# Pool-side layer-norm scale and shift factors in the pipelined FFN–attention–FFN kernel: order of the small vector operations and the constant they use

A Trainium2 kernel in raw Bass, reviewed for correctness before it was run.

## The reference

~~~python
import numpy as np
import jax
import jax.numpy as jnp
def _softmax(x, axis=-1):
    return jax.nn.softmax(x, axis=axis)
def _gelu(x):
    return jax.nn.gelu(x, approximate=True)
def _silu(x):
    return jax.nn.silu(x)
def _sigmoid(x):
    return jax.nn.sigmoid(x)
def _layernorm(x, axis=-1, eps=1e-05):
    m = jnp.mean(x, axis=axis, keepdims=True)
    v = jnp.var(x, axis=axis, keepdims=True)
    return (x - m) / jnp.sqrt(v + eps)
def _scatter_add(tgt, idx, src, axis=0):
    return tgt.at[idx].add(src)
def _segment_sum(src, seg, n):
    return jax.ops.segment_sum(src, seg, n)
kernel_name = 'mk_macaron_d1_jaxref_r4_042ac3'
def setup_inputs(seed: int=0):
    np.random.seed(seed)
    _w = jnp.asarray
    def _L0_attn_setup():
        import jax, jax.numpy as jnp
        import numpy as np
        D = 256
        H = 16
        HKV = 4
        HD = D // H
        L = 64
        EPS = 1e-06
        LN_EPS = 1e-05
        B, S = (2, 256)
        def _feat(x):
            return jax.nn.elu(x) + 1.0
        key = jax.random.key(seed)
        ks = jax.random.split(key, 8)
        w = lambda k, shape: jax.random.normal(k, shape, jnp.float32) * 0.02
        return {'x': jax.random.normal(ks[0], (B, S, D), jnp.float32), 'Wq': w(ks[1], (D, D)), 'bq': jnp.zeros((D,), jnp.float32), 'Wk': w(ks[2], (D, HKV * HD)), 'bk': jnp.zeros((HKV * HD,), jnp.float32), 'Wv': w(ks[3], (D, HKV * HD)), 'bv': jnp.zeros((HKV * HD,), jnp.float32), 'Wc': w(ks[4], (HKV * HD, L)), 'We': w(ks[5], (L, HKV * HD)), 'Wo': w(ks[6], (D, D)), 'bo': jnp.zeros((D,), jnp.float32), 'gamma': jnp.ones((D,), jnp.float32), 'beta': jnp.zeros((D,), jnp.float32)}
    _L0_attn_in = _L0_attn_setup()
    def _L0_ffn_setup():
        import jax, jax.numpy as jnp
        import numpy as np
        DIM = 256
        def _reference_tuple_inner(x, W_r, W_k, W_v, mu_r, mu_k):
            B, T, C = x.shape
            x_prev = jnp.concatenate([jnp.zeros((B, 1, C), x.dtype), x[:, :-1, :]], axis=1)
            xr = mu_r * x + (1.0 - mu_r) * x_prev
            xk = mu_k * x + (1.0 - mu_k) * x_prev
            r = jax.nn.sigmoid(jnp.einsum('btc,dc->btd', xr, W_r))
            k = jnp.einsum('btc,dc->btd', xk, W_k)
            k_act = jnp.square(jax.nn.relu(k))
            out = r * jnp.einsum('btc,dc->btd', k_act, W_v)
            new_state = x[:, -1, :]
            return (out, new_state)
        key = jax.random.key(seed)
        ks = jax.random.split(key, 6)
        B, T, C = (8, 512, DIM)
        x = jax.random.normal(ks[0], (B, T, C), dtype=jnp.float32)
        s = 1.0 / np.sqrt(C)
        W_r = jax.random.uniform(ks[1], (C, C), jnp.float32, -s, s)
        W_k = jax.random.uniform(ks[2], (C, C), jnp.float32, -s, s)
        W_v = jax.random.uniform(ks[3], (C, C), jnp.float32, -s, s)
        mu_r = jax.random.uniform(ks[4], (C,), jnp.float32)
        mu_k = jax.random.uniform(ks[5], (C,), jnp.float32)
        return {'x': x, 'W_r': W_r, 'W_k': W_k, 'W_v': W_v, 'mu_r': mu_r, 'mu_k': mu_k}
    _L0_ffn_in = _L0_ffn_setup()
    _d = {'L0_attn_x': _L0_attn_in['x'], 'L0_attn_Wq': _L0_attn_in['Wq'], 'L0_attn_bq': _L0_attn_in['bq'], 'L0_attn_Wk': _L0_attn_in['Wk'], 'L0_attn_bk': _L0_attn_in['bk'], 'L0_attn_Wv': _L0_attn_in['Wv'], 'L0_attn_bv': _L0_attn_in['bv'], 'L0_attn_Wc': _L0_attn_in['Wc'], 'L0_attn_We': _L0_attn_in['We'], 'L0_attn_Wo': _L0_attn_in['Wo'], 'L0_attn_bo': _L0_attn_in['bo'], 'L0_attn_gamma': _L0_attn_in['gamma'], 'L0_attn_beta': _L0_attn_in['beta'], 'L0_ffn_W_r': _L0_ffn_in['W_r'], 'L0_ffn_W_k': _L0_ffn_in['W_k'], 'L0_ffn_W_v': _L0_ffn_in['W_v'], 'L0_ffn_mu_r': _L0_ffn_in['mu_r'], 'L0_ffn_mu_k': _L0_ffn_in['mu_k']}
    _x0 = _d['L0_attn_x']
    _d['L0_attn_x'] = jax.random.normal(jax.random.fold_in(jax.random.key(seed), 1), (8, 1024, 256), dtype=_x0.dtype)
    del _x0
    return _d
def reference(L0_attn_x, L0_attn_Wq, L0_attn_bq, L0_attn_Wk, L0_attn_bk, L0_attn_Wv, L0_attn_bv, L0_attn_Wc, L0_attn_We, L0_attn_Wo, L0_attn_bo, L0_attn_gamma, L0_attn_beta, L0_ffn_W_r, L0_ffn_W_k, L0_ffn_W_v, L0_ffn_mu_r, L0_ffn_mu_k):
    def _L0_attn_ref(x, Wq, bq, Wk, bk, Wv, bv, Wc, We, Wo, bo, gamma, beta):
        import jax, jax.numpy as jnp
        import numpy as np
        D = 256
        H = 16
        HKV = 4
        HD = D // H
        L = 64
        EPS = 1e-06
        LN_EPS = 1e-05
        B, S = (2, 256)
        def _feat(x):
            return jax.nn.elu(x) + 1.0
        b, s, _ = x.shape
        residual = x
        q = x @ Wq + bq
        k = x @ Wk + bk
        v = x @ Wv + bv
        k = k @ Wc @ We
        v = v @ Wc @ We
        q = q.reshape(b, s, H, HD).transpose(0, 2, 1, 3)
        k = k.reshape(b, s, HKV, HD).transpose(0, 2, 1, 3)
        v = v.reshape(b, s, HKV, HD).transpose(0, 2, 1, 3)
        rep = H // HKV
        k = jnp.repeat(k, rep, axis=1)
        v = jnp.repeat(v, rep, axis=1)
        qf = _feat(q)
        kf = _feat(k)
        kv = jnp.einsum('bhsf,bhsd->bhsfd', kf, v)
        kv_cum = jnp.cumsum(kv, axis=2)
        num = jnp.einsum('bhsf,bhsfd->bhsd', qf, kv_cum)
        den = jnp.einsum('bhsf,bhsf->bhs', qf, jnp.cumsum(kf, axis=2))[..., None] + EPS
        o = num / den
        o = o.transpose(0, 2, 1, 3).reshape(b, s, D)
        o = o @ Wo + bo
        y = residual + o
        mu = jnp.mean(y, axis=-1, keepdims=True)
        var = jnp.var(y, axis=-1, keepdims=True)
        return (y - mu) / jnp.sqrt(var + LN_EPS) * gamma + beta
    def _L0_ffn_ref(x, W_r, W_k, W_v, mu_r, mu_k):
        import jax, jax.numpy as jnp
        import numpy as np
        DIM = 256
        def _reference_tuple_inner(x, W_r, W_k, W_v, mu_r, mu_k):
            B, T, C = x.shape
            x_prev = jnp.concatenate([jnp.zeros((B, 1, C), x.dtype), x[:, :-1, :]], axis=1)
            xr = mu_r * x + (1.0 - mu_r) * x_prev
            xk = mu_k * x + (1.0 - mu_k) * x_prev
            r = jax.nn.sigmoid(jnp.einsum('btc,dc->btd', xr, W_r))
            k = jnp.einsum('btc,dc->btd', xk, W_k)
            k_act = jnp.square(jax.nn.relu(k))
            out = r * jnp.einsum('btc,dc->btd', k_act, W_v)
            new_state = x[:, -1, :]
            return (out, new_state)
        return _reference_tuple_inner(x, W_r, W_k, W_v, mu_r, mu_k)[0]
    x = L0_attn_x
    x = x + 0.5 * _L0_ffn_ref(_layernorm(x, axis=-1), L0_ffn_W_r, L0_ffn_W_k, L0_ffn_W_v, L0_ffn_mu_r, L0_ffn_mu_k)
    x = x + _L0_attn_ref(_layernorm(x, axis=-1), L0_attn_Wq, L0_attn_bq, L0_attn_Wk, L0_attn_bk, L0_attn_Wv, L0_attn_bv, L0_attn_Wc, L0_attn_We, L0_attn_Wo, L0_attn_bo, L0_attn_gamma, L0_attn_beta)
    x = x + 0.5 * _L0_ffn_ref(_layernorm(x, axis=-1), L0_ffn_W_r, L0_ffn_W_k, L0_ffn_W_v, L0_ffn_mu_r, L0_ffn_mu_k)
    return x
_drawn_inputs = setup_inputs
def setup_inputs(seed=0):
    import zlib
    import numpy as np
    out = dict(_drawn_inputs(seed))
    spreads = {'L0_attn_bq': (0.0, 2.0),
     'L0_attn_bk': (0.0, 2.0),
     'L0_attn_bv': (0.0, 0.8),
     'L0_attn_bo': (0.0, 0.53),
     'L0_attn_gamma': (1.0, 0.2),
     'L0_attn_beta': (0.0, 0.1)}
    factors = {'L0_attn_Wq': 8.0,
     'L0_attn_Wk': 8.0,
     'L0_attn_Wv': 8.0,
     'L0_attn_Wc': 8.0,
     'L0_attn_We': 8.0,
     'L0_attn_Wo': 8.0,
     'L0_ffn_W_r': 4.256,
     'L0_ffn_mu_r': 8.0}
    for name, (base, spread) in spreads.items():
        noise = np.random.default_rng([zlib.crc32(name.encode()), seed]).standard_normal(out[name].shape)
        drawn = base * np.exp(spread * noise) if base else spread * noise
        out[name] = jnp.asarray(drawn.astype(out[name].dtype))
    for name, factor in factors.items():
        out[name] = (out[name] * factor).astype(out[name].dtype)
    return out
~~~

## The kernel before

This version failed with a data race:

~~~text
RaceCondition: Single-core race (core 0)
READ(f1_negm) without proper synchronization with prior op WRITE(f1_negm) which is Pool instruction #34, but this READ is only synchronized with Pool instructions through #33.
Prior Instruction I-2872 :  PL TensorScalarPtr out=[dt.float32@f1_negm_set:[[2, 128], [1, 2]]] in=[dt.float32@f1_mv_set:[[4, 128], [2, 2]], -1] op0=AluOpType.mult reverse0=False op1=AluOpType.bypass reverse1=False apply_transpose=False is_tensor_scalar_addr=False is_scalar_tensor_tensor=False is_tensor_tensor_scan=False negate_second_output=False 
Current Instruction I-2874 :  PL TensorTensor wait:S[f1_rstd_done]>=1 out=[dt.float32@f1_nmr_set:[[2, 128], [1, 2]]] in=[dt.float32@f1_negm_set:[[2, 128], [1, 2]], dt.float32@f1_rstd_set:[[2, 128], [1, 2]]] op=AluOpType.mult  update:S[f1_nmr_done]++1
~~~

~~~python
from contextlib import ExitStack
import concourse.bass as bass
from concourse import mybir
F32 = mybir.dt.float32
ALU = mybir.AluOpType
ACT = mybir.ActivationFunctionType
P = 128
EPS_LN = 1e-5
EPS_DEN = 1e-6
def macaron_program(nc, x, Wq, bq, Wk, bk, Wv, bv, Wc, We, Wo, bo, gamma, beta, W_r, W_k, W_v, mu_r, mu_k, out):
    B, S, D = x.shape
    KV = Wk.shape[1]
    HD = 16
    J = KV // HD
    G = D // KV
    C = 32
    NC = P // C
    V1 = HD + 1
    VW = J * V1
    CI = D // P
    NB = B // 2
    NT = S // P
    STEPS = NB * NT
    assert D == CI * P and J * C == P and 2 * KV == P and STEPS % 2 == 0
    ctx = ExitStack()
    with ctx:
        def sb(name, *shape):
            return ctx.enter_context(nc.sbuf_tensor(name, list(shape), F32))
        def sem(name):
            return ctx.enter_context(nc.semaphore(name))
        wr_raw, wk_raw, wv_raw = (sb(f"{n}_raw", P, CI, D) for n in ("wr", "wk", "wv"))
        wrT, wkT, wvT = (sb(f"{n}T", P, CI, D) for n in ("wr", "wk", "wv"))
        wq_raw = sb("wq_raw", P, CI, D)
        wqG = sb("wqG", P, CI, G, KV)
        wo_p = sb("wo_p", P, CI, D)
        kraw, vraw = sb("kraw", P, CI, KV), sb("vraw", P, CI, KV)
        krawT, vrawT = sb("krawT", KV, CI, P), sb("vrawT", KV, CI, P)
        wc_sb, we_sb, wcT, wce = (sb(n, KV, KV) for n in ("wc_sb", "we_sb", "wcT", "wce"))
        wkv = sb("wkv", P, CI, 2 * KV)
        bkc, bvc = sb("bkc", KV, 1), sb("bvc", KV, 1)
        bk1_rep, bv_rep = sb("bk1_rep", P, KV), sb("bv_rep", P, KV)
        bq1 = sb("bq1", P, G)
        bo_rep, gamma_rep, beta_rep = sb("bo_rep", P, D), sb("gamma_rep", P, D), sb("beta_rep", P, D)
        mur, muk = sb("mur", P, CI), sb("muk", P, CI)
        ident = sb("ident", P, P)
        causal = sb("causal", P, C)
        vmask = sb("vmask", P, J, V1)
        smask = sb("smask", P, J, V1)
        kmask = sb("kmask", P, J)
        spread = sb("spread", P, NC, J, C)
        eps_ln, spacer = sb("eps_ln", P, 2), sb("spacer", P, 1)
        neg_half = sb("neg_half", P, 2)
        class Ffn:
            pass
        def ffn_buffers(n):
            f = Ffn()
            f.stats, f.mv = sb(f"{n}_stats", P, 2, 6), sb(f"{n}_mv", P, 2, 2)
            f.veps, f.rstd = sb(f"{n}_veps", P, 2), sb(f"{n}_rstd", P, 2)
            f.negm, f.nmr = sb(f"{n}_negm", P, 2), sb(f"{n}_nmr", P, 2)
            f.h = sb(f"{n}_h", P, 2, D)
            f.hT = sb(f"{n}_hT", P, CI, 2, P + 1)
            f.carry = sb(f"{n}_carry", P, NT + 1, CI, 2)
            f.d = sb(f"{n}_d", P, CI, 2, P)
            f.xk, f.xr = sb(f"{n}_xk", P, CI, 2, P), sb(f"{n}_xr", P, CI, 2, P)
            f.relu, f.ka = sb(f"{n}_relu", P, CI, 2, P), sb(f"{n}_ka", P, CI, 2, P)
            f.th, f.t1 = sb(f"{n}_th", P, 2, D), sb(f"{n}_t1", P, 2, D)
            f.s = {s: sem(f"{n}_{s}_done") for s in
                   ("stats", "mv", "veps", "rstd", "nmr", "h", "hTp", "hT", "edge", "d", "xk", "xr",
                    "kp", "relu", "ka", "rp", "th", "vp", "t1", "y")}
            return f
        f1, f2 = ffn_buffers("f1"), ffn_buffers("f2")
        x_in = sb("x_in", P, 2, 2, D)
        x1 = sb("x1", P, 2, 2, D)
        x2 = sb("x2", P, 2, 2, D)
        x3 = sb("x3", P, 2, 2, D)
        f1.src, f1.dst, f2.src, f2.dst = x_in, x1, x2, x3
        a_stats, a_mv = sb("a_stats", P, 2, 6), sb("a_mv", P, 2, 2)
        a_veps, a_rstd, a_negm, a_nmr = (sb(f"a_{n}", P, 2) for n in ("veps", "rstd", "negm", "nmr"))
        h2 = sb("h2", P, 2, D)
        h2b = sb("h2b", P, 2, 2, D)
        x1b = sb("x1b", P, 2, 2, D)
        h2T = sb("h2T", P, CI, 2, P)
        yk, ek = sb("yk", P, 2, KV), sb("ek", P, 2, KV)
        kf = sb("kf", P, 2, KV)
        vaug = sb("vaug", P, 2, 2, J, V1)
        kfT = sb("kfT", P, P)
        kbd = sb("kbd", P, NC, J, C)
        yq, eq = sb("yq", P, G, P), sb("eq", P, G, P)
        qf = sb("qf", P, 2, G, P)
        vbd = sb("vbd", P, 2, NC, VW)
        am = sb("am", P, 2, NC, G, C)
        sp = sb("sp", P, NC, VW)
        st = sb("st", P, 2, NC, VW)
        st_carry = sb("st_carry", P, NT + 1, VW)
        den, rden = sb("den", P, 2, J * G), sb("rden", P, 2, J * G)
        attn = sb("attn", P, 2, D)
        attnT = sb("attnT", P, CI, 2, P)
        y = sb("y", P, 2, D)
        y_stats, y_mv = sb("y_stats", P, 2, 6), sb("y_mv", P, 2, 2)
        y_veps, y_rstd = sb("y_veps", P, 2), sb("y_rstd", P, 2)
        z = sb("z", P, 2, D)
        def psum(name):
            return ctx.enter_context(nc.psum_tensor(name, [P, 512], F32))
        bank_T, bank_K, bank_R, bank_V, bank_Q, bank_KV, bank_0, bank_1 = (
            psum(n) for n in ("bank_T", "bank_K", "bank_R", "bank_V", "bank_Q", "bank_KV", "bank_0", "bank_1"))
        psT = bank_T[:, :].rearrange("q (c p t) -> q c p t", c=CI, p=2)
        psK = bank_K[:, :].rearrange("q (c n) -> q c n", c=CI)
        psR = bank_R[:, :].rearrange("q (p d) -> q p d", p=2)
        psV = bank_V[:, :].rearrange("q (p d) -> q p d", p=2)
        psQ = bank_Q[:, :].rearrange("q (g t) -> q g t", g=G)
        psKV = bank_KV[:, 0:4 * KV].rearrange("q (p n) -> q p n", p=2)
        psKT = bank_KV[:, 4 * KV:4 * KV + P]
        psS = bank_KV[:, 0:NC * VW].rearrange("q (c n) -> q c n", c=NC)
        psO = [b[:, 0:G * VW].rearrange("q (g j d) -> q g j d", g=G, j=J) for b in (bank_Q, bank_KV)]
        psVB = [b[:, 0:NC * VW].rearrange("q (c n) -> q c n", c=NC) for b in (bank_0, bank_1)]
        psA = [b[:, :].rearrange("q (c g t) -> q c g t", c=NC, g=G) for b in (bank_0, bank_1)]
        psW = bank_0[:, :].rearrange("q (p d) -> q p d", p=2)
        w_loaded = sem("w_loaded")
        x_loaded, stored = [sem("x_loaded0"), sem("x_loaded1")], sem("stored")
        consts = sem("consts")
        mask_step = sem("mask_step")
        setup_pe, setup_dve = sem("setup_pe"), sem("setup_dve")
        A = {n: sem(f"a_{n}_done") for n in (
            "stats", "mv", "veps", "rstd", "nmr", "h", "hTp", "hT", "h2b", "x1b", "kvp", "qp", "yk", "vaug",
            "ek", "kf", "kTp", "kT", "kbd", "yq", "eq", "qf", "vb0p", "vb1p", "vb0", "vb1", "Sp", "sp",
            "st0", "st", "stc", "A0p", "A1p", "A0", "A1", "O0p", "O1p", "den0", "den1", "rden0", "rden1",
            "o0", "o1", "oTp", "oT", "wp", "y", "ystats", "ymv", "yveps", "yrstd", "z", "x2")}
        x_dram = x.rearrange("(p b) (n t) c -> b n t p c", p=2, t=P)
        out_dram = out.rearrange("(p b) (n t) c -> b n t p c", p=2, t=P)
        loads = []
        def row(v):
            return v.rearrange("(a c) -> a c", a=1)
        for dst, src in ((wr_raw, W_r), (wk_raw, W_k), (wv_raw, W_v), (wq_raw, Wq), (kraw, Wk), (vraw, Wv)):
            loads.append((dst[:], src.rearrange("(o q) c -> q o c", q=P)))
        for dst, src in ((wc_sb, Wc), (we_sb, We)):
            loads.append((dst[:], src))
        for g in range(G):
            for j in range(J):
                q0 = (g % 2) * KV + j * HD
                loads.append((wo_p[q0:q0 + HD, g // 2, :], Wo[(j * G + g) * HD:(j * G + g + 1) * HD, :]))
        for dst, src in ((bkc, bk), (bvc, bv)):
            loads.append((dst[:], src.rearrange("(q a) -> q a", a=1)))
        for p in range(2):
            for j in range(J):
                q0 = p * KV + j * HD
                loads.append((bq1[q0:q0 + HD, :],
                              bq.rearrange("(j g f) -> j f g", j=J, g=G)[j]))
        for dst, src in ((bo_rep, bo), (gamma_rep, gamma), (beta_rep, beta)):
            loads.append((dst[:], row(src).broadcast_to([P, D])))
        for dst, src in ((mur, mu_r), (muk, mu_k)):
            loads.append((dst[:], src.rearrange("(c q) -> q c", q=P)))
        W_ALL = 16 * len(loads)
        LAST = STEPS - 1
        def iterations(eng, body):
            for i in (-1, 0, 1, 2, 3):
                body(i, i % 2)
            with eng.Fori(2, STEPS // 2 - 1) as m:
                for u in range(2):
                    body(m * 2 + u, u)
            for i in range(STEPS - 2, STEPS + 3):
                body(i, i % 2)
        def has(k):
            return not isinstance(k, int) or 0 <= k <= LAST
        def upto(k):
            return min(k, LAST) + 1 if isinstance(k, int) else k + 1
        block = ctx.enter_context(nc.Block())
        @block.sync
        def _(sp_eng):
            def load(k, u):
                sp_eng.dma_start(x_in[:, u], x_dram[k // NT, k % NT]).then_inc(x_loaded[u], 16)
            load(0, 0)
            for dst, src in loads:
                sp_eng.dma_start(dst, src, allow_slow_non_contiguous=True).then_inc(w_loaded, 16)
            load(1, 1)
            def body(i, u):
                if has(i) and has(i + 2):
                    sp_eng.wait_ge(f1.s["y"], upto(i))
                    load(i + 2, u)
            for i in (0, 1):
                body(i, i % 2)
            with sp_eng.Fori(1, STEPS // 2 - 1) as m:
                for u in range(2):
                    body(m * 2 + u, u)
        @block.tensor
        def _(pe):
            mm, tr = nc.tensor.matmul, nc.tensor.transpose
            pe.wait_ge(consts, 1)
            pe.wait_ge(w_loaded, W_ALL)
            for raw, bank in ((wr_raw, bank_T), (wk_raw, bank_K), (wv_raw, bank_R)):
                for ci in range(CI):
                    for do in range(CI):
                        last = tr(bank[:, ci * D + do * P:ci * D + (do + 1) * P],
                                  raw[:, do, ci * P:(ci + 1) * P], ident[:])
                last.then_inc(setup_pe, 1)
            for raw, bank in ((kraw, bank_V), (vraw, bank_Q)):
                for ci in range(CI):
                    last = tr(bank[0:KV, ci * P:(ci + 1) * P], raw[:, ci, :], ident[:])
                last.then_inc(setup_pe, 1)
            tr(bank_KV[0:KV, 0:KV], wc_sb[:], ident[0:KV, 0:KV]).then_inc(setup_pe, 1)
            pe.wait_ge(setup_dve, 6)
            mm(bank_0[0:KV, 0:KV], wcT[:], we_sb[:], start=True, stop=True).then_inc(setup_pe, 1)
            pe.wait_ge(setup_dve, 7)
            for ci in range(CI):
                for n, t in enumerate((krawT, vrawT)):
                    o = ci * 2 * KV + n * KV
                    last = mm(bank_1[:, o:o + KV], t[:, ci, :], wce[:], start=True, stop=True)
            last.then_inc(setup_pe, 1)
            for n, b in enumerate((bkc, bvc)):
                last = mm(bank_KV[:, n * KV:(n + 1) * KV], b[:].broadcast_to([KV, P]), wce[:],
                          start=True, stop=True)
            last.then_inc(setup_pe, 1)
            pe.wait_ge(setup_dve, 14)
            def ffn_T(f, k, prev_T, prev_count):
                pe.wait_ge(f.s["h"], upto(k))
                if prev_T is not None:
                    pe.wait_ge(prev_T, prev_count)
                for p in range(2):
                    for ci in range(CI):
                        last = tr(psT[:, ci, p, :], f.h[:, p, ci * P:(ci + 1) * P], ident[:])
                last.then_inc(f.s["hTp"], 1)
            def ffn_K(f, k, bank_user, bank_count):
                pe.wait_ge(f.s["xk"], upto(k))
                if bank_user is not None:
                    pe.wait_ge(bank_user, bank_count)
                for co in range(CI):
                    for ci in range(CI):
                        last = mm(psK[:, co, :], wkT[:, ci, co * P:(co + 1) * P],
                                  f.xk[:, ci].rearrange("q p t -> q (p t)"), start=ci == 0, stop=ci == CI - 1)
                last.then_inc(f.s["kp"], 1)
            def ffn_R(f, k, bank_user, bank_count):
                pe.wait_ge(f.s["xr"], upto(k))
                if bank_user is not None:
                    pe.wait_ge(bank_user, bank_count)
                for p in range(2):
                    for ci in range(CI):
                        last = mm(psR[:, p, :], f.xr[:, ci, p, :], wrT[:, ci, :], start=ci == 0, stop=ci == CI - 1)
                last.then_inc(f.s["rp"], 1)
            def ffn_V(f, k, bank_user, bank_count):
                pe.wait_ge(f.s["ka"], upto(k))
                if bank_user is not None:
                    pe.wait_ge(bank_user, bank_count)
                for p in range(2):
                    for ci in range(CI):
                        last = mm(psV[:, p, :], f.ka[:, ci, p, :], wvT[:, ci, :], start=ci == 0, stop=ci == CI - 1)
                last.then_inc(f.s["vp"], 1)
            def body(i, u):
                a, b, c = i, i - 1, i - 2
                if has(b):
                    pe.wait_ge(A["h"], upto(b))
                    pe.wait_ge(f1.s["hT"], upto(b + 1))
                    for p in range(2):
                        for ci in range(CI):
                            last = tr(psT[:, ci, p, :], h2[:, p, ci * P:(ci + 1) * P], ident[:])
                    last.then_inc(A["hTp"], 1)
                if has(a):
                    ffn_K(f1, a, *((f2.s["relu"], upto(a - 3)) if has(a - 3) else (None, 0)))
                if has(b):
                    pe.wait_ge(A["hT"], upto(b))
                    if has(b - 1):
                        pe.wait_ge(A["o1"], upto(b - 1))
                    for p in range(2):
                        for ci in range(CI):
                            last = mm(psKV[:, p, :], h2T[:, ci, p, :], wkv[:, ci, :], start=ci == 0, stop=ci == CI - 1)
                    last.then_inc(A["kvp"], 1)
                    if has(b - 1):
                        pe.wait_ge(A["o0"], upto(b - 1))
                    for g in range(G):
                        for ci in range(CI):
                            for p in range(2):
                                last = mm(psQ[p * KV:(p + 1) * KV, g, :], wqG[:, ci, g, :], h2T[:, ci, p, :],
                                          start=ci == 0, stop=ci == CI - 1)
                    last.then_inc(A["qp"], 1)
                if has(a):
                    ffn_R(f1, a, *((f2.s["th"], upto(a - 3)) if has(a - 3) else (None, 0)))
                if has(b):
                    pe.wait_ge(A["kf"], upto(b))
                    tr(psKT, kf[:].rearrange("q p n -> q (p n)"), ident[:]).then_inc(A["kTp"], 1)
                    for p, bank_free in ((0, "y"), (1, "A1")):
                        pe.wait_ge(A["vaug"], upto(b))
                        if has(b - 1):
                            pe.wait_ge(A[bank_free], upto(b - 1))
                        for n in range(NC):
                            last = mm(psVB[p][:, n, :],
                                      spread[:, n].rearrange("q j s -> q (j s)"),
                                      vaug[:, 1 - u, p].rearrange("q j d -> q (j d)"), start=True, stop=True)
                        last.then_inc(A[f"vb{p}p"], 1)
                if has(c):
                    ffn_T(f2, c, A["hT"], upto(c + 1))
                if has(b):
                    pe.wait_ge(A["kT"], upto(b))
                    for n in range(NC):
                        for p in range(2):
                            last = mm(psS[p * KV:(p + 1) * KV, n, :], kf[0:(n + 1) * C, p, :],
                                      vaug[0:(n + 1) * C, 1 - u, p].rearrange("q j d -> q (j d)"),
                                      start=True, stop=True)
                    last.then_inc(A["Sp"], 1)
                if has(a):
                    ffn_V(f1, a, *((f2.s["t1"], upto(a - 3)) if has(a - 3) else (None, 0)))
                if has(b):
                    for p in range(2):
                        pe.wait_ge(A["qf"], upto(b))
                        pe.wait_ge(A["kbd"], upto(b))
                        pe.wait_ge(A[f"vb{p}"], upto(b))
                        for n in range(NC):
                            last = mm(psA[p][:, n].rearrange("q g t -> q (g t)"),
                                      kbd[p * KV:(p + 1) * KV, n].rearrange("q j s -> q (j s)"),
                                      qf[p * KV:(p + 1) * KV, 1 - u, :, n * C:(n + 1) * C], start=True, stop=True)
                        last.then_inc(A[f"A{p}p"], 1)
                if has(c):
                    ffn_K(f2, c, f1.s["relu"], upto(c + 2))
                def attend(p):
                    pe.wait_ge(A[f"A{p}"], upto(b))
                    pe.wait_ge(A["st"], upto(b))
                    for g in range(G):
                        for n in range(NC):
                            mm(psO[p][n * C:(n + 1) * C, g].rearrange("q j d -> q (j d)"), am[:, p, n, g, :],
                               vbd[:, p, n, :], start=g == 0, stop=False, skip_group_check=True,
                               tile_position=(0, n * C))
                    for g in range(G):
                        for n in range(NC):
                            last = mm(psO[p][n * C:(n + 1) * C, g].rearrange("q j d -> q (j d)"),
                                      qf[p * KV:(p + 1) * KV, 1 - u, g, n * C:(n + 1) * C],
                                      st[p * KV:(p + 1) * KV, 1 - u, n, :], start=False, stop=g == G - 1,
                                      skip_group_check=True, tile_position=(p * KV, n * C))
                    last.then_inc(A[f"O{p}p"], 1)
                if has(b):
                    attend(0)
                if has(c):
                    ffn_R(f2, c, f1.s["th"], upto(c + 2))
                if has(b):
                    attend(1)
                if has(a + 1):
                    ffn_T(f1, a + 1, *((A["oT"], upto(a - 2)) if has(a - 2) else (None, 0)))
                if has(c):
                    ffn_V(f2, c, f1.s["t1"], upto(c + 2))
                if has(b):
                    pe.wait_ge(A["o0"], upto(b))
                    pe.wait_ge(A["o1"], upto(b))
                    pe.wait_ge(f1.s["hT"], upto(b + 2))
                    for p in range(2):
                        for ci in range(CI):
                            last = tr(psT[:, ci, p, :], attn[:, p, ci * P:(ci + 1) * P], ident[:])
                    last.then_inc(A["oTp"], 1)
                    pe.wait_ge(A["oT"], upto(b))
                    for p in range(2):
                        for ci in range(CI):
                            last = mm(psW[:, p, :], attnT[:, ci, p, :], wo_p[:, ci, :], start=ci == 0, stop=ci == CI - 1)
                    last.then_inc(A["wp"], 1)
            iterations(pe, body)
        @block.scalar
        def _(act):
            activation = nc.scalar.activation
            def normalise(s, k, dst, src, rstd, nmr):
                act.wait_ge(s["nmr"], upto(k))
                for p in range(2):
                    last = activation(dst[:, p, :], src[:, p, :], ACT.Identity, bias=nmr[:, p:p + 1],
                                      scale=rstd[:, p:p + 1])
                last.then_inc(s["h"], 1)
            def evacuate_hT(f, k):
                act.wait_ge(f.s["hTp"], upto(k))
                activation(f.hT[:, :, :, 1:], psT, ACT.Copy).then_inc(f.s["hT"], 1)
            def k_activation(f, k):
                act.wait_ge(f.s["kp"], upto(k))
                activation(f.relu[:].rearrange("q c p t -> q (c p t)"), bank_K[:, :], ACT.Relu).then_inc(f.s["relu"], 1)
                act.wait_ge(f.s["relu"], upto(k))
                activation(f.ka[:], f.relu[:], ACT.Square).then_inc(f.s["ka"], 1)
            def r_activation(f, k):
                act.wait_ge(f.s["rp"], upto(k))
                activation(f.th[:], psR, ACT.Tanh, scale=0.5).then_inc(f.s["th"], 1)
            def body(i, u):
                a, b, c = i, i - 1, i - 2
                if has(b):
                    act.wait_ge(A["hTp"], upto(b))
                    activation(h2T[:], psT, ACT.Copy).then_inc(A["hT"], 1)
                if has(a):
                    k_activation(f1, a)
                if has(b):
                    act.wait_ge(A["yk"], upto(b))
                    activation(ek[:], yk[:], ACT.Exp, bias=-1.0).then_inc(A["ek"], 1)
                if has(c):
                    normalise(f2.s, c, f2.h, x2[:, u], f2.rstd, f2.nmr)
                if has(b):
                    act.wait_ge(A["yq"], upto(b))
                    activation(eq[:], yq[:], ACT.Exp, bias=-1.0).then_inc(A["eq"], 1)
                if has(a):
                    r_activation(f1, a)
                if has(b):
                    act.wait_ge(A["kTp"], upto(b))
                    activation(kfT[:], psKT, ACT.Copy).then_inc(A["kT"], 1)
                if has(c):
                    evacuate_hT(f2, c)
                if has(a + 1):
                    normalise(f1.s, a + 1, f1.h, x_in[:, 1 - u], f1.rstd, f1.nmr)
                if has(c):
                    k_activation(f2, c)
                    r_activation(f2, c)
                if has(a):
                    normalise(A, a, h2, x1[:, u], a_rstd, a_nmr)
                if has(a + 1):
                    evacuate_hT(f1, a + 1)
                if has(b):
                    act.wait_ge(A["oTp"], upto(b))
                    activation(attnT[:], psT, ACT.Copy).then_inc(A["oT"], 1)
                if has(c):
                    act.wait_ge(f2.s["y"], upto(c))
                    act.dma_start(out_dram[c // NT, c % NT], x3[:, u]).then_inc(stored, 16)
            iterations(act, body)
            act.wait_ge(stored, 16 * STEPS)
        @block.vector
        def _(dve):
            v = nc.vector
            dve.wait_ge(setup_pe, 1)
            v.tensor_copy(wrT[:].rearrange("q c d -> q (c d)"), bank_T[:, :]).then_inc(setup_dve, 1)
            dve.wait_ge(setup_pe, 2)
            v.tensor_copy(wkT[:].rearrange("q c d -> q (c d)"), bank_K[:, :]).then_inc(setup_dve, 1)
            dve.wait_ge(setup_pe, 3)
            v.tensor_scalar(wvT[:].rearrange("q c d -> q (c d)"), bank_R[:, :], 0.25, None, ALU.mult).then_inc(setup_dve, 1)
            for n, (t, bank) in enumerate(((krawT, bank_V), (vrawT, bank_Q))):
                dve.wait_ge(setup_pe, 4 + n)
                v.tensor_copy(t[:].rearrange("q c d -> q (c d)"), bank[0:KV, 0:CI * P]).then_inc(setup_dve, 1)
            dve.wait_ge(setup_pe, 6)
            v.tensor_copy(wcT[:], bank_KV[0:KV, 0:KV]).then_inc(setup_dve, 1)
            dve.wait_ge(setup_pe, 7)
            v.tensor_copy(wce[:], bank_0[0:KV, 0:KV]).then_inc(setup_dve, 1)
            dve.wait_ge(setup_pe, 8)
            v.tensor_copy(wkv[:].rearrange("q c d -> q (c d)"), bank_1[:, 0:CI * 2 * KV]).then_inc(setup_dve, 1)
            dve.wait_ge(setup_pe, 9)
            v.tensor_scalar(bk1_rep[:], bank_KV[:, 0:KV], 1.0, None, ALU.add).then_inc(setup_dve, 1)
            v.tensor_copy(bv_rep[:], bank_KV[:, KV:2 * KV]).then_inc(setup_dve, 1)
            for ci in range(CI):
                v.tensor_copy(wqG[:, ci], wq_raw[:, ci].rearrange("q (j g f) -> q g j f", j=J, g=G)).then_inc(setup_dve, 1)
            v.tensor_scalar(bq1[:], bq1[:], 1.0, None, ALU.add).then_inc(setup_dve, 1)
            dve.wait_ge(consts, 2)
            v.tensor_copy(spread[:], ident[:].rearrange("q (c s) -> q c s", c=NC).unsqueeze(2)
                          .broadcast_to([P, NC, J, C])).then_inc(setup_dve, 1)
            dve.wait_ge(setup_dve, 14)
            def statistics(src, stats, mv, s, stats_name, mv_name, k):
                for p in range(2):
                    last = v.bn_stats(stats[:, p, :], src[:, p, :])
                last.then_inc(s[stats_name], 1)
                dve.wait_ge(s[stats_name], upto(k))
                v.memset(spacer[:], 0.0)
                for p in range(2):
                    last = v.bn_aggr(mv[:, p, :], stats[:, p, :])
                last.then_inc(s[mv_name], 1)
            def mix(f, k, dst, mu, name):
                for ci in range(CI):
                    last = v.scalar_tensor_tensor(out=dst[:, ci], in0=f.d[:, ci], scalar=mu[:, ci:ci + 1],
                                                  in1=f.hT[:, ci, :, 0:P], op0=ALU.mult, op1=ALU.add)
                last.then_inc(f.s[name], 1)
            def mixes(f, k):
                dve.wait_ge(f.s["d"], upto(k))
                mix(f, k, f.xk, muk, "xk")
                mix(f, k, f.xr, mur, "xr")
            def gate(f, k):
                dve.wait_ge(f.s["th"], upto(k))
                dve.wait_ge(f.s["vp"], upto(k))
                v.scalar_tensor_tensor(out=f.t1[:], in0=f.th[:], scalar=1.0, in1=psV, op0=ALU.add,
                                       op1=ALU.mult).then_inc(f.s["t1"], 1)
            def normalise_attention(p, b):
                dve.wait_ge(A[f"O{p}p"], upto(b))
                v.tensor_scalar(den[:, p].rearrange("q (g j) -> q g j", g=G), psO[p][:, :, :, HD], EPS_DEN, None,
                                ALU.add).then_inc(A[f"den{p}"], 1)
                dve.wait_ge(A[f"den{p}"], upto(b))
                v.reciprocal(rden[:, p], den[:, p]).then_inc(A[f"rden{p}"], 1)
                dve.wait_ge(A[f"rden{p}"], upto(b))
                v.tensor_tensor(attn[:, p].rearrange("q (n d) -> q n d", d=HD),
                                psO[p].rearrange("q g j d -> q (g j) d")[:, :, 0:HD],
                                rden[:, p].unsqueeze(2).broadcast_to([P, J * G, HD]),
                                ALU.mult).then_inc(A[f"o{p}"], 1)
            def body(i, u):
                a, b, c = i, i - 1, i - 2
                if has(a):
                    mixes(f1, a)
                if has(c):
                    dve.wait_ge(A["h2b"], upto(c))
                    dve.wait_ge(A["wp"], upto(c))
                    v.tensor_tensor(y[:], psW, h2b[:, u], ALU.add).then_inc(A["y"], 1)
                    dve.wait_ge(A["y"], upto(c))
                    statistics(y, y_stats, y_mv, A, "ystats", "ymv", c)
                if has(b):
                    dve.wait_ge(A["kvp"], upto(b))
                    v.tensor_tensor(yk[:], psKV[:, :, 0:KV], bk1_rep[:].unsqueeze(1).broadcast_to([P, 2, KV]),
                                    ALU.add).then_inc(A["yk"], 1)
                    for p in range(2):
                        last = v.tensor_tensor(vaug[:, 1 - u, p, :, 0:HD],
                                               psKV[:, p, KV:2 * KV].rearrange("q (j d) -> q j d", j=J),
                                               bv_rep[:].rearrange("q (j d) -> q j d", j=J), ALU.add)
                    last.then_inc(A["vaug"], 1)
                if has(c):
                    dve.wait_ge(A["yrstd"], upto(c))
                    for p in range(2):
                        last = v.scalar_tensor_tensor(out=z[:, p], in0=y[:, p], scalar=y_mv[:, p, 0:1],
                                                      in1=gamma_rep[:], op0=ALU.subtract, op1=ALU.mult)
                    last.then_inc(A["z"], 1)
                    dve.wait_ge(A["x1b"], upto(c))
                    dve.wait_ge(A["z"], upto(c))
                    for p in range(2):
                        last = v.scalar_tensor_tensor(out=x2[:, u, p], in0=z[:, p], scalar=y_rstd[:, p:p + 1],
                                                      in1=x1b[:, u, p], op0=ALU.mult, op1=ALU.add)
                    last.then_inc(A["x2"], 1)
                if has(b):
                    dve.wait_ge(A["ek"], upto(b))
                    v.scalar_tensor_tensor(out=kf[:], in0=yk[:], scalar=1.0, in1=ek[:], op0=ALU.max,
                                           op1=ALU.min).then_inc(A["kf"], 1)
                if has(c):
                    dve.wait_ge(A["x2"], upto(c))
                    statistics(x2[:, u], f2.stats, f2.mv, f2.s, "stats", "mv", c)
                if has(b):
                    dve.wait_ge(A["qp"], upto(b))
                    v.tensor_tensor(yq[:], psQ, bq1[:].unsqueeze(2).broadcast_to([P, G, P]),
                                    ALU.add).then_inc(A["yq"], 1)
                    dve.wait_ge(A["eq"], upto(b))
                    v.scalar_tensor_tensor(out=qf[:, 1 - u], in0=yq[:], scalar=1.0, in1=eq[:], op0=ALU.max,
                                           op1=ALU.min).then_inc(A["qf"], 1)
                    for p in range(2):
                        dve.wait_ge(A[f"vb{p}p"], upto(b))
                        v.tensor_tensor(vbd[:, p], psVB[p],
                                        vmask[:].rearrange("q j d -> q (j d)").unsqueeze(1).broadcast_to([P, NC, VW]),
                                        ALU.mult).then_inc(A[f"vb{p}"], 1)
                    dve.wait_ge(A["Sp"], upto(b))
                    v.tensor_tensor(sp[:], psS,
                                    smask[:].rearrange("q j d -> q (j d)").unsqueeze(1).broadcast_to([P, NC, VW]),
                                    ALU.mult).then_inc(A["sp"], 1)
                if has(c):
                    mixes(f2, c)
                if has(a):
                    gate(f1, a)
                if has(b):
                    for p in range(2):
                        dve.wait_ge(A[f"A{p}p"], upto(b))
                        v.tensor_tensor(am[:, p].rearrange("q c g t -> q (c g) t"),
                                        psA[p].rearrange("q c g t -> q (c g) t"),
                                        causal[:].unsqueeze(1).broadcast_to([P, NC * G, C]),
                                        ALU.mult).then_inc(A[f"A{p}"], 1)
                if has(a + 1):
                    dve.wait_ge(x_loaded[1 - u], 16 * ((a + 1) // 2 + 1))
                    statistics(x_in[:, 1 - u], f1.stats, f1.mv, f1.s, "stats", "mv", a + 1)
                if has(a):
                    dve.wait_ge(f1.s["y"], upto(a))
                    statistics(x1[:, u], a_stats, a_mv, A, "stats", "mv", a)
                if has(b):
                    normalise_attention(0, b)
                    normalise_attention(1, b)
                if has(c):
                    gate(f2, c)
            iterations(dve, body)
        @block.gpsimd
        def _(pool):
            g_ = nc.gpsimd
            count = [0]
            def in_turn(ins):
                count[0] += 1
                ins.then_inc(mask_step, 1)
                pool.wait_ge(mask_step, count[0])
            def keep(t, base, pattern, channel):
                in_turn(g_.affine_select(out=t, in_=t, compare_op=ALU.is_ge, fill=0.0, base=base, pattern=pattern,
                                         channel_multiplier=channel))
            in_turn(g_.memset(ident[:], 0.0))
            g_.affine_select(out=ident[:], in_=ident[:], compare_op=ALU.not_equal, fill=1.0, base=0,
                             pattern=[[-1, P]], channel_multiplier=1).then_inc(consts, 1)
            for t in (causal, vmask, smask, kmask):
                in_turn(g_.memset(t[:], 1.0))
            for j in range(J):
                keep(causal[j * C:(j + 1) * C], 0, [[1, C]], -1)
            keep(vmask[:], 0, [[-C, J], [0, V1]], 1)
            keep(vmask[:], C - 1, [[C, J], [0, V1]], -1)
            for p in range(2):
                q = slice(p * KV, (p + 1) * KV)
                keep(smask[q], 0, [[-HD, J], [0, V1]], 1)
                keep(smask[q], HD - 1, [[HD, J], [0, V1]], -1)
                keep(kmask[q], 0, [[-HD, J]], 1)
                keep(kmask[q], HD - 1, [[HD, J]], -1)
            for f in (f1, f2):
                in_turn(g_.memset(f.carry[:, 0], 0.0))
            in_turn(g_.memset(st_carry[:, 0], 0.0))
            in_turn(g_.memset(eps_ln[:], EPS_LN))
            in_turn(g_.memset(neg_half[:], -0.5))
            g_.memset(vaug[:, :, :, :, HD:], 1.0).then_inc(consts, 1)
            pool.wait_ge(consts, 2)
            pool.wait_ge(w_loaded, W_ALL)
            def inverse_deviation(s, mv_name, names, mv, veps, rstd, k):
                pool.wait_ge(s[mv_name], upto(k))
                g_.tensor_tensor(veps[:], mv[:, :, 1], eps_ln[:], ALU.add).then_inc(s[names[0]], 1)
                pool.wait_ge(s[names[0]], upto(k))
                g_.tensor_tensor(rstd[:], veps[:], neg_half[:], ALU.pow).then_inc(s[names[1]], 1)
            def norm_factors(s, mv, veps, rstd, negm, nmr, k):
                inverse_deviation(s, "mv", ("veps", "rstd"), mv, veps, rstd, k)
                g_.tensor_scalar(negm[:], mv[:, :, 0], -1.0, None, ALU.mult)
                pool.wait_ge(s["rstd"], upto(k))
                g_.tensor_tensor(nmr[:], negm[:], rstd[:], ALU.mult).then_inc(s["nmr"], 1)
            def difference(f, k):
                n = k % NT
                pool.wait_ge(f.s["hT"], upto(k))
                g_.tensor_copy(f.hT[:, :, :, 0], f.carry[:, n]).then_inc(f.s["edge"], 1)
                g_.tensor_copy(f.carry[:, n + 1], f.hT[:, :, :, P])
                pool.wait_ge(f.s["edge"], upto(k))
                g_.tensor_tensor(f.d[:], f.hT[:, :, :, 1:], f.hT[:, :, :, 0:P], ALU.subtract).then_inc(f.s["d"], 1)
            def residual(f, k, u):
                pool.wait_ge(f.s["t1"], upto(k))
                g_.tensor_tensor(f.dst[:, u], f.src[:, u], f.t1[:], ALU.add).then_inc(f.s["y"], 1)
            def body(i, u):
                a, b, c = i, i - 1, i - 2
                if has(c):
                    inverse_deviation(A, "ymv", ("yveps", "yrstd"), y_mv, y_veps, y_rstd, c)
                    norm_factors(f2.s, f2.mv, f2.veps, f2.rstd, f2.negm, f2.nmr, c)
                if has(b):
                    pool.wait_ge(A["kT"], upto(b))
                    g_.tensor_tensor(kbd[:], kfT[:].rearrange("q (c s) -> q c s", c=NC).unsqueeze(2).broadcast_to([P, NC, J, C]),
                                     kmask[:].unsqueeze(1).unsqueeze(3).broadcast_to([P, NC, J, C]),
                                     ALU.mult).then_inc(A["kbd"], 1)
                    n = b % NT
                    g_.tensor_copy(st[:, 1 - u, 0], st_carry[:, n]).then_inc(A["st0"], 1)
                    pool.wait_ge(A["sp"], upto(b))
                    pool.wait_ge(A["st0"], upto(b))
                    g_.tensor_tensor(st[:, 1 - u, 1:], sp[:, 0:NC - 1],
                                     st[:, 1 - u, 0].unsqueeze(1).broadcast_to([P, NC - 1, VW]),
                                     ALU.add).then_inc(A["st"], 1)
                    g_.tensor_tensor(st_carry[:, n + 1], sp[:, NC - 1], st[:, 1 - u, 0], ALU.add).then_inc(A["stc"], 1)
                if has(c):
                    difference(f2, c)
                if has(a):
                    residual(f1, a, u)
                if has(a + 1):
                    norm_factors(f1.s, f1.mv, f1.veps, f1.rstd, f1.negm, f1.nmr, a + 1)
                if has(a):
                    norm_factors(A, a_mv, a_veps, a_rstd, a_negm, a_nmr, a)
                    pool.wait_ge(A["h"], upto(a))
                    g_.tensor_tensor(h2b[:, u], h2[:], bo_rep[:].unsqueeze(1).broadcast_to([P, 2, D]),
                                     ALU.add).then_inc(A["h2b"], 1)
                    g_.tensor_tensor(x1b[:, u], x1[:, u], beta_rep[:].unsqueeze(1).broadcast_to([P, 2, D]),
                                     ALU.add).then_inc(A["x1b"], 1)
                if has(a + 1):
                    difference(f1, a + 1)
                if has(c):
                    if has(c - 2):
                        pool.wait_ge(stored, 16 * (c - 1))
                    residual(f2, c, u)
            iterations(pool, body)
_INS = ['L0_attn_x', 'L0_attn_Wq', 'L0_attn_bq', 'L0_attn_Wk', 'L0_attn_bk', 'L0_attn_Wv', 'L0_attn_bv',
        'L0_attn_Wc', 'L0_attn_We', 'L0_attn_Wo', 'L0_attn_bo', 'L0_attn_gamma', 'L0_attn_beta',
        'L0_ffn_W_r', 'L0_ffn_W_k', 'L0_ffn_W_v', 'L0_ffn_mu_r', 'L0_ffn_mu_k']
def kernel(**inputs):
    import numpy as _np
    import concourse.bacc as _bacc
    from concourse import mybir as _mybir
    from concourse.bass_utils import run_bass_kernel_spmd as _run
    nc = _bacc.Bacc("TRN2", target_bir_lowering=False, num_devices=1)
    arrays, args = {}, []
    for name in _INS:
        a = _np.ascontiguousarray(inputs[name])
        arrays[f"in_{name}_dram"] = a
        args.append(nc.dram_tensor(f"in_{name}_dram", a.shape, _mybir.dt.from_np(a.dtype), kind="ExternalInput").ap())
    shape = inputs['L0_attn_x'].shape
    args.append(nc.dram_tensor("out_0_dram", shape, _mybir.dt.float32, kind="ExternalOutput").ap())
    macaron_program(nc, *args)
    r = _run(nc, [arrays], core_ids=[0])
    return r.results[0]["out_0_dram"]
~~~

## The change

The kernel runs a half-step FFN, linear attention and a second half-step FFN as a three-stage software pipeline over 32 steps, with hand-placed semaphores on five engines. The change orders the Pool instructions that build the layer-norm factors so that the negated mean is issued before the variance chain, and the existing wait on `rstd` covers both inputs of `nmr`. The negation becomes a `tensor_tensor` multiply by a constant tile, `neg_one`. The wait on the statistics moves out of `inverse_deviation` to its callers.

~~~diff
--- before.py
+++ after.py
@@ -48,8 +48,9 @@
         smask = sb("smask", P, J, V1)
         kmask = sb("kmask", P, J)
         spread = sb("spread", P, NC, J, C)
         eps_ln, spacer = sb("eps_ln", P, 2), sb("spacer", P, 1)
+        neg_one = sb("neg_one", P, 2)
         neg_half = sb("neg_half", P, 2)
         class Ffn:
             pass
         def ffn_buffers(n):
@@ -574,20 +575,21 @@
             for f in (f1, f2):
                 in_turn(g_.memset(f.carry[:, 0], 0.0))
             in_turn(g_.memset(st_carry[:, 0], 0.0))
             in_turn(g_.memset(eps_ln[:], EPS_LN))
+            in_turn(g_.memset(neg_one[:], -1.0))
             in_turn(g_.memset(neg_half[:], -0.5))
             g_.memset(vaug[:, :, :, :, HD:], 1.0).then_inc(consts, 1)
             pool.wait_ge(consts, 2)
             pool.wait_ge(w_loaded, W_ALL)
-            def inverse_deviation(s, mv_name, names, mv, veps, rstd, k):
-                pool.wait_ge(s[mv_name], upto(k))
+            def inverse_deviation(s, names, mv, veps, rstd, k):
                 g_.tensor_tensor(veps[:], mv[:, :, 1], eps_ln[:], ALU.add).then_inc(s[names[0]], 1)
                 pool.wait_ge(s[names[0]], upto(k))
                 g_.tensor_tensor(rstd[:], veps[:], neg_half[:], ALU.pow).then_inc(s[names[1]], 1)
             def norm_factors(s, mv, veps, rstd, negm, nmr, k):
-                inverse_deviation(s, "mv", ("veps", "rstd"), mv, veps, rstd, k)
-                g_.tensor_scalar(negm[:], mv[:, :, 0], -1.0, None, ALU.mult)
+                pool.wait_ge(s["mv"], upto(k))
+                g_.tensor_tensor(negm[:], mv[:, :, 0], neg_one[:], ALU.mult)
+                inverse_deviation(s, ("veps", "rstd"), mv, veps, rstd, k)
                 pool.wait_ge(s["rstd"], upto(k))
                 g_.tensor_tensor(nmr[:], negm[:], rstd[:], ALU.mult).then_inc(s["nmr"], 1)
             def difference(f, k):
                 n = k % NT
@@ -601,9 +603,10 @@
                 g_.tensor_tensor(f.dst[:, u], f.src[:, u], f.t1[:], ALU.add).then_inc(f.s["y"], 1)
             def body(i, u):
                 a, b, c = i, i - 1, i - 2
                 if has(c):
-                    inverse_deviation(A, "ymv", ("yveps", "yrstd"), y_mv, y_veps, y_rstd, c)
+                    pool.wait_ge(A["ymv"], upto(c))
+                    inverse_deviation(A, ("yveps", "yrstd"), y_mv, y_veps, y_rstd, c)
                     norm_factors(f2.s, f2.mv, f2.veps, f2.rstd, f2.negm, f2.nmr, c)
                 if has(b):
                     pool.wait_ge(A["kT"], upto(b))
                     g_.tensor_tensor(kbd[:], kfT[:].rearrange("q (c s) -> q c s", c=NC).unsqueeze(2).broadcast_to([P, NC, J, C]),
~~~

## The check

The check is the build for the chip, then a run in the instruction-level simulator with its race detector on. The run must end, and the outputs must be finite and agree with the reference within bounds. The ways it can end:

A. it passes
B. a data race: two accesses to the same memory (SBUF, PSUM or DRAM) that nothing orders, a PSUM bank conflict among them
C. a semaphore race: a wait that different increments can meet, or an increment or clear that is not ordered with a wait and can change what the wait sees
D. deadlock or hang: instructions wait on each other for ever, whether the build finds the cycle, the simulator stops, or the run times out
E. NaN or inf turns up in an output or on the way
F. wrong values: finite, but they differ from the reference by more than the check allows
G. a read of memory that was never written or still holds another tile's data, or an access out of bounds
H. the build refuses the kernel: no space, an operand or instruction that the hardware rules do not allow, or a check of the builder such as low-precision accumulation
I. the chip stops the program with an error

## The review, before the run

**The changed chain.** Pool now issues `negm`, `veps`, `rstd`, `nmr`. The earlier report had `negm` at #34 and the wait reaching only #33. Now `negm` is #N, `veps` #N+1 and `rstd` #N+2, and `pool.wait_ge(s["rstd"], upto(k))` reaches #N+2. The earlier report shows that `nmr`'s read of `negm` needs synchronization with the Pool instruction that writes it; this completion wait covers both operands. The same function serves f1, f2 and A.

**Moved wait.** `norm_factors` waits `s["mv"]` before the first read of `mv`. The y path waits `A["ymv"]` at its call. No caller lost its wait.

**`neg_one`.** It is [P, 2], filled through `in_turn`, and completes before `consts` reaches 2. Shapes match `mv[:, :, 0]`.

**Reuse of `negm`, `nmr`, `rstd`, `mv`.** Pool waits `f.s["hT"]` in `difference` (or `A["h"]`) after each use, so ACT and the previous `nmr` have finished before the next write. DVE rewrites f1/f2 `mv` only after `mixes` waited `d`. `a_mv` is protected by the wait on `f1.s["y"]`, and `y_mv` by the `yrstd` wait.

**Other Pool read-after-write.**
- `f.carry[:, n + 1]` and `st_carry[:, n + 1]` have no direct wait. Later self-waits (`veps`, `rstd`, `edge`) fall between that write and the next step's read.
- `x1b` reads `x1` after the self-waits of `norm_factors(A…)`.
- `st` waits `st0` and `sp`.

**PSUM banks.**
- bank_T: the h2 transposes wait `f1.s["hT"]` and follow PE's own `oT` wait. f2's wait `A["hT"]`. f1's wait `h(a+1)`, which ACT issues after f2's evacuation. The attn transposes wait `hT(a+1)`. At i=31 there is no a+1, but `ffn_K(f2, c)` already waited on `xk`, which follows that evacuation.
- bank_K/R/V alternate through `relu`, `th` and `t1`.
- bank_0 cycles vb0, A0, `y`; bank_1 cycles vb1, A1; bank_Q waits `o0`; bank_KV waits `kf`, `kT`, `st`, `o1`.
- `attend` starts only at g == 0 per quadrant; later g columns find clear bits and overwrite, then the second loop accumulates.

**Double buffers.** `h2b[:, u]` and `x1b[:, u]` for a = c+2 are written in the same trip in which DVE reads c. The write follows `A["h"](a)` or Pool's earlier `A["mv"](a)` wait; DVE's statistics for `mv(a)` follow its `y` and `x2` reads. `sp` is rewritten after DVE waited Pool's `yrstd` of the same trip, past the old `stc`.

**Counts.** Bodies cover -1..3, 4..29 and 30..34, with parity correct. `upto` clips at 32, which every per-step semaphore reaches. `setup_dve` totals 14; loads total 39, so `W_ALL` is 624. `x_loaded` asks 16 for steps 0 and 1, then 32 for steps 2 and 3, one semaphore per slot.

**Deadlock.** Each trip was walked: f1 mix, K/R, attention projections, f2 statistics, Pool factors, f2 transpose, f1 gate, next statistics, A factors, attention output, f2 gate, store. No engine waits on work placed behind its own wait.

**Numerics.** The 0.25 in `wvT` is tanh-form sigmoid times the half step. `min(max(k+1,1),exp(k))` equals elu+1. Prefix sums, masks and the head order in `wo_p` agree with the reference. Carry index 0 stays zero for each sequence.

**Least trusted place.** `pool.wait_ge(stored, 16 * (c - 1))`. At c=2 it asks for 16, while stores 0 and 1 may both be in flight on one semaphore, because store 1 is issued after `f2.y(1)` with no wait on store 0. Eight increments from each would meet it. The Trainium skill's DMA page warns against exactly this sharing. In time, store c-2 has a whole trip to land, and both stores leave on the ACT queue. A detector that orders completions by queue accepts it; one that does not would report a semaphore race here, in trip i=4. This code is unchanged, but the earlier run stopped before reaching it.

Everything past trip -1 is untested by the earlier run, which leaves some risk in values and ordering.

A 0.64, B 0.10, C 0.13, D 0.03, E 0.01, F 0.05, G 0.02, H 0.015, I 0.005.

Forecast: A.

## The result

The version failed with a semaphore race.

~~~text
SemaphoreRace: Pool (I-3150) waits for semaphore $143 stored >= 16, which can be met by Activation (I-1807) (incremented it to 16) and also by Activation (I-1844) (incremented it to 32): on hardware the wait may pass after either.
~~~

## The repair

A later version passed the same check. Against the failing version:

~~~diff
--- before.py
+++ after.py
@@ -117,7 +117,7 @@
         psA = [b[:, :].rearrange("q (c g t) -> q c g t", c=NC, g=G) for b in (bank_0, bank_1)]
         psW = bank_0[:, :].rearrange("q (p d) -> q p d", p=2)
         w_loaded = sem("w_loaded")
-        x_loaded, stored = [sem("x_loaded0"), sem("x_loaded1")], sem("stored")
+        x_loaded, stored = [sem("x_loaded0"), sem("x_loaded1")], [sem("stored0"), sem("stored1")]
         consts = sem("consts")
         mask_step = sem("mask_step")
         setup_pe, setup_dve = sem("setup_pe"), sem("setup_dve")
@@ -404,9 +404,10 @@
                     activation(attnT[:], psT, ACT.Copy).then_inc(A["oT"], 1)
                 if has(c):
                     act.wait_ge(f2.s["y"], upto(c))
-                    act.dma_start(out_dram[c // NT, c % NT], x3[:, u]).then_inc(stored, 16)
+                    act.dma_start(out_dram[c // NT, c % NT], x3[:, u]).then_inc(stored[u], 16)
             iterations(act, body)
-            act.wait_ge(stored, 16 * STEPS)
+            for u in range(2):
+                act.wait_ge(stored[u], 16 * (STEPS // 2))
         @block.vector
         def _(dve):
             v = nc.vector
@@ -637,7 +638,7 @@
                     difference(f1, a + 1)
                 if has(c):
                     if has(c - 2):
-                        pool.wait_ge(stored, 16 * (c - 1))
+                        pool.wait_ge(stored[u], 16 * (c // 2))
                     residual(f2, c, u)
             iterations(pool, body)
 _INS = ['L0_attn_x', 'L0_attn_Wq', 'L0_attn_bq', 'L0_attn_Wk', 'L0_attn_bk', 'L0_attn_Wv', 'L0_attn_bv',
~~~

## Why

**The fault.** All output stores increment one semaphore, and Pool waits for an intermediate value of it.
- ACT, at the end of each trip with a valid `c`: `act.dma_start(out_dram[c // NT, c % NT], x3[:, u]).then_inc(stored, 16)`.
- Pool, before it overwrites the same `x3` slot in `residual(f2, c, u)`: `pool.wait_ge(stored, 16 * (c - 1))`.

The wait is meant to say that store c-2, the last reader of `x3[:, u]`, has finished. The count says only that some 16·(c-1) increments have arrived. That proves it only if store c-1 cannot contribute before store c-2 has finished.

**The arithmetic.** The threshold is 16 only for c = 2, so the reported wait belongs to trip i = 4, u = 0, the first trip of the `Fori`. In trip 3, c = 1 and `has(c - 2)` is false. The increments that bring `stored` to 16 and 32 are the first two stores: c = 0 in trip 2 and c = 1 in trip 3.

Directly before each store ACT waits on `f2.s["y"]`, and it does not wait on `stored` until after its last trip. Store 1 can therefore be issued with store 0 in flight.

By the time Pool reaches the wait, store 1 has certainly been issued. Earlier in trip 4, Pool executes `pool.wait_ge(A["kT"], upto(b))` with b = 3. ACT raises that count in its own trip 4, after the store that ends trip 3.

So 16 can be reached by increments of both stores, for example eight from each. The message reports the ambiguity: the wait "can be met by" I-1807 "and also by" I-1844. The same pattern recurs for every later c up to 31, where stores c-2 and c-1 share the count.

**The repair.** `stored` becomes two semaphores. Slot `u` equals the parity of c, since c = i - 2, so stores c-2 and c use `stored[u]` and store c-1 uses the other.

The new wait is `pool.wait_ge(stored[u], 16 * (c // 2))`:
- c = 2 asks for 16 on `stored[0]`, after store 0 alone.
- c = 3 asks for 16 on `stored[1]`, after store 1 alone.
- c = 4 asks for 32 on `stored[0]`, after stores 0 and 2.

The next store on the same semaphore is store c. It waits for `f2.s["y"]` of c, which Pool raises in the `residual` after this wait. At the wait, every increment issued on that semaphore is therefore needed to meet it. This is a cure and not only a quieter check, because the count now proves that the last reader of the slot is done.

The declaration, the increment and the Pool wait carry the repair. The closing loop, `act.wait_ge(stored[u], 16 * (STEPS // 2))`, follows from the split: 16 stores per parity, 256 on each. The old closing wait for 16·32 = 512 needed every store and was sound.

**What is unrelated.** The reviewed change (`neg_one`, the earlier `negm`, the moved `mv` wait) touches neither `stored` nor `x3`. The `f1_negm` race of the earlier run is no longer reported, and the passing version keeps those lines. The `stored` lines were already in the version before; that run reported the `f1_negm` race instead.

**Not settled.** The message does not show how the checker ranks completions of two DMAs from one queue, only that it does not accept the queue as an order here. No run shows `x3` actually overwritten early.

## On a chip

It could do harm: the wait may pass before store c-2 has finished reading `x3[:, u]`, and Pool could then overwrite data still on its way to `out`. This rests on the Trainium skill's DMA page, which says completion is not FIFO per issuing engine and reports stale data when two in-flight DMAs shared a semaphore. Store c-2 is issued at the end of trip i-2 and the wait stands near the end of trip i, so it has nearly two trips of time; how often the fault would happen is not shown.

## The review in hindsight

The review named the cause and chose another letter. It singled out `pool.wait_ge(stored, 16 * (c - 1))`, gave c = 2, the value 16, trip i=4 and the split of eight increments from each store, and cited the page that warns against it. Then it weighed against this: "In time, store c-2 has a whole trip to land, and both stores leave on the ACT queue. A detector that orders completions by queue accepts it; one that does not would report a semaphore race here".

Neither point is an ordering. A trip of time is not a semaphore, and the page it cited says that one issuing engine's DMAs need not complete in order. The review left open which kind of detector runs, and its odds favoured the accepting kind without support.

The code settled the matter: ACT has no wait on `stored` between two stores, so two can be outstanding on one count at an intermediate threshold. The same kernel already gives its `x` loads one semaphore per slot, `x_loaded0` and `x_loaded1`, and the review noted that. The suspicion was never closed by a line, yet C received only 0.13.

Its clearing of the `negm` chain stands: the passing version keeps that order.

## What to carry to other kernels

For each wait on a DMA semaphore, list every DMA on that semaphore that can have been issued by then. If their increments total more than the threshold, and no wait holds the others back until the counted ones have landed, the count alone does not prove which transfer has landed, even when all come from one queue. A semaphore for each buffer slot in flight, or a wait for the full total, removes that sharing; in either case check that any further DMA on the same semaphore is held back until the wait has passed or, by a wait of its own, until the counted transfers have landed. When a repair clears one reported race, recheck the untouched semaphores too, since the next run may report a fault that was already there.
